# A change to a kernel

A Trainium2 kernel in Tile for eight cores. Each change is traced through the code before it is run; then its result is given, and at the end why.

## The inputs

From the reference program:

~~~python
kernel_name = 'mk_decoder_preln_d1_seqx_r4_b7de1d'
~~~

The reference program's inputs, by name, type and shape, before any split over the cores:

~~~text
x: bfloat16 [2, 512, 1024]
ctx_4096: bfloat16 [2, 1024, 1024]
L0_attn_W_in: bfloat16 [4096, 1024]
L0_attn_conv_w: bfloat16 [2048, 4]
L0_attn_conv_b: bfloat16 [2048]
L0_attn_Wx: bfloat16 [96, 2048]
L0_attn_dt_ln_w: bfloat16 [64]
L0_attn_b_ln_w: bfloat16 [16]
L0_attn_c_ln_w: bfloat16 [16]
L0_attn_Wdt: bfloat16 [2048, 64]
L0_attn_dt_bias: bfloat16 [2048]
L0_attn_A: bfloat16 [2048, 16]
L0_attn_D_param: bfloat16 [2048]
L0_attn_W_out: bfloat16 [1024, 2048]
L0_xattn_x1_scale: bfloat16 [1]
L0_xattn_x1_zp: bfloat16 [1]
L0_xattn_x2_scale: bfloat16 [1]
L0_xattn_x2_zp: bfloat16 [1]
L0_ffn_w_gate: bfloat16 [2752, 1024]
L0_ffn_w_up: bfloat16 [2752, 1024]
L0_ffn_w_down: bfloat16 [1024, 2752]
~~~

## The kernel

This version passes the check below.

~~~python
from contextlib import ExitStack
import concourse.bass as bass
import concourse.tile as tile
from concourse import mybir
from concourse.replica_groups import PhysicalAddress, logical_to_physical_core_id
from concourse.kernels.custom_comms.operand import get_peer_info
from concourse.dve_ops import TENSOR_TENSOR_REDUCE_ADD_MAX, TENSOR_TENSOR_REDUCE_MULT_MAX
BF = mybir.dt.bfloat16
F16 = mybir.dt.float16
F32 = mybir.dt.float32
U8 = mybir.dt.uint8
ALU = mybir.AluOpType
ACT = mybir.ActivationFunctionType
AX = mybir.AxisListType
ALL = [list(range(8))]
MAGIC = 1536.0
def input_shard_spec():
    q4 = ("core_b", "hbm")
    all8 = ("core_a", "core_b", "hbm")
    return {
        "x": ("core_a", None, None),
        "ctx_4096": ("core_a", None, None),
        "L0_attn_conv_w": (q4, None),
        "L0_attn_conv_b": (q4,),
        "L0_attn_Wx": (None, q4),
        "L0_attn_Wdt": (q4, None),
        "L0_attn_dt_bias": (q4,),
        "L0_attn_A": (q4, None),
        "L0_attn_D_param": (q4,),
        "L0_attn_W_out": (all8, None),
        "L0_ffn_w_gate": (all8, None),
        "L0_ffn_w_up": (all8, None),
        "L0_ffn_w_down": (all8, None),
    }
def peers(arm):
    rank = arm.logical % 8
    chip = [PhysicalAddress.from_phys(logical_to_physical_core_id(arm.logical - rank + r, arm.node_id_4), node_id=arm.node_id_4)
            for r in range(8)]
    return rank, chip, lambda a, b: get_peer_info(chip[a], chip[b]).peer_dma_mask
def to_rank0(tc, cc, sem, dst, src):
    for arm in tc.SwitchCoreId([mybir.EngineType.Pool], n=128):
        rank, chip, mask = peers(arm)
        cc.remote_dma(dst[:, rank], src, remote_sem=sem, pid=chip[0].pnc, routing_id=chip[0].rid, dma_engine_mask=mask(rank, 0))
        if rank == 0:
            cc.wait_inc(sem, sum(bin(mask(r, 0)).count("1") for r in range(8)), acquire=[dst])
def to_batch(tc, cc, sem, dst, src):
    for arm in tc.SwitchCoreId([mybir.EngineType.Pool], n=128):
        rank, chip, mask = peers(arm)
        others = [rank ^ i for i in (3, 2, 1)]
        for i, to in enumerate(others):
            cc.remote_dma(dst[:, i], src, remote_sem=sem, pid=chip[to].pnc, routing_id=chip[to].rid, dma_engine_mask=mask(rank, to))
        cc.wait_inc(sem, sum(bin(mask(r, rank)).count("1") for r in others), acquire=[dst])
def swap_in_batch(tc, cc, sem, dst, src):
    for arm in tc.SwitchCoreId([mybir.EngineType.Pool], n=128):
        rank, chip, mask = peers(arm)
        others = [rank ^ i for i in (3, 2, 1)]
        for to in others:
            cc.remote_dma(dst[:, rank], src[:, to], remote_sem=sem, pid=chip[to].pnc, routing_id=chip[to].rid, dma_engine_mask=mask(rank, to))
        cc.wait_inc(sem, sum(bin(mask(r, rank)).count("1") for r in others), acquire=[dst])
def kernel(tc: tile.TileContext, ins: dict, outs: list) -> None:
    nc = tc.nc
    V, S, G, T = nc.vector, nc.scalar, nc.gpsimd, nc.tensor
    out = outs[0]
    pid = nc.partition_id()
    q = pid % 4
    b4 = (pid // 4) * 4
    es = ExitStack()
    P = es.enter_context(tc.sbuf_pool(name="P", bufs=1))
    X_es, O_es, SC_es, PRE_es = ExitStack(), ExitStack(), ExitStack(), ExitStack()
    XP = X_es.enter_context(tc.sbuf_pool(name="XP", bufs=1, side="right"))
    DR = es.enter_context(tc.tile_pool(name="DR", bufs=1, space=bass.MemoryType.DRAM))
    psY = es.enter_context(tc.psum_pool(name="psY", bufs=2))
    psT = es.enter_context(tc.psum_pool(name="psT", bufs=2))
    PSA_es, PSB_es = ExitStack(), ExitStack()
    psa = [PSA_es.enter_context(tc.psum_pool(name="psA", bufs=4))]
    def bank(shape=(128, 512), dt=F32):
        return psa[0].tile(list(shape), dt, name="bank")
    def ybank():
        return psY.tile([128, 512], F32, name="ybank")
    def tbank(dt=BF):
        return psT.tile([128, 1024], dt, name="tbank")
    def bcast(stream, dst, src, pattern="R p f -> S p R f", kind="repeat"):
        with tc.collective(replica_groups=ALL, shared_outs=[dst], sems=1, stream=stream) as cc:
            inc = cc.remote_dma_broadcast_einops(dst, src, remote_sem=cc.sems[0], **{kind: pattern})
            cc.wait_inc(cc.sems[0], inc, acquire=[dst])
    ident = P.tile([128, 128], BF, name="ident")
    ident16 = P.tile([128, 128], F16, name="ident16")
    ones = P.tile([128, 128], BF, name="ones")
    mhalf = P.tile([128, 8], F32, name="mhalf")
    nmagic = P.tile([128, 1], F32, name="nmagic")
    pmagic = P.tile([128, 1], F32, name="pmagic")
    qs_b = P.tile([128, 4], BF, name="qs_b")
    qs = P.tile([128, 4], F32, name="qs")
    qinv = P.tile([128, 4], F32, name="qinv")
    nzp = P.tile([128, 2], F32, name="nzp")
    s12 = P.tile([128, 1], F32, name="s12")
    s11 = P.tile([128, 1], F32, name="s11")
    A_sb = P.tile([128, 4, 16], F32, name="A_sb")
    vecs = P.tile([128, 12], F32, name="vecs")
    diagD = P.tile([128, 4, 128], BF, name="diagD")
    wdtT = P.tile([64, 4, 128], BF, name="wdtT")
    dtT = P.tile([64, 512], BF, name="dtT")
    bcn = P.tile([128, 4, 32], BF, name="bcn")
    CT = P.tile([16, 512], BF, name="CT")
    u = P.tile([128, 4, 512], BF, name="u")
    gate = P.tile([128, 4, 512], BF, name="gate")
    xo = P.tile([128, 1024], BF, name="xo")
    yrecv = [P.tile([128, 8, 128], BF, name=f"yrecv{c}") for c in range(4)]
    ys = [P.tile([128, 2, 512], BF, name=f"ys{i}") for i in range(2)]
    snds = {}
    def new_snd(tag):
        snds[tag] = P.tile([128, 2816], BF, name="snd_" + tag, tag="snd", bufs=2)
    ctxq = XP.tile([128, 8, 1024], BF, name="ctxq")
    V.memset(ones[:], 1.0)
    V.memset(mhalf[:], -0.5)
    for y in ys:
        V.memset(y[:], 0.0)
    V.memset(nmagic[:], -MAGIC)
    V.memset(pmagic[:], MAGIC)
    G.affine_select(out=ident[:], in_=ones[:], compare_op=ALU.is_equal, fill=0.0, base=0,
                    pattern=[[-1, 128]], channel_multiplier=1)
    S.preload_act_table_set("silu_and_others")
    PE_E, ACT_E, DVE_E, POOL_E, SP_E = (mybir.EngineType.PE, mybir.EngineType.Activation, mybir.EngineType.DVE,
                                        mybir.EngineType.Pool, mybir.EngineType.SP)
    def keep_warm(n, ps=None):
        ps = bank()[:] if ps is None else ps
        for _ in range(n):
            m = T.matmul(ps.rearrange("p (a t) -> p a t", a=4), ones[:], ones[:].unsqueeze(1).to_broadcast([128, 4, 128]), start=True, stop=True)
        return m
    RW_es, P2_es = ExitStack(), ExitStack()
    RW = RW_es.enter_context(tc.sbuf_pool(name="RW", bufs=1, side="right"))
    raw_g = RW.tile([128, 3, 1024], BF, name="raw_g", tag="gd", bufs=1)
    raw_u = RW.tile([128, 3, 1024], BF, name="raw_u")
    R2 = P2_es.enter_context(tc.sbuf_pool(name="PRE2", bufs=1, side="right"))
    xT = R2.tile([128, 8, 512], BF, name="xT")
    wTg = R2.tile([128, 4, 8, 128], BF, name="wTg")
    raw_o = R2.tile([128, 2048], BF, name="raw_o")
    craw67 = [R2.tile([128, 1024], BF, name=f"craw{k}") for k in (6, 7)]
    R = PRE_es.enter_context(tc.sbuf_pool(name="PRE", bufs=1))
    x_sb = R.tile([128, 4, 1024], BF, name="x_sb")
    xns = [R.tile([128, 1024], BF, name=f"xn{i}") for i in range(4)]
    dconv = R.tile([128, 2, 4, 128], BF, name="dconv")
    up = [R.tile([128, 516], BF, name=f"up{c}") for c in range(4)]
    wi = [R.tile([128, 1024], BF, name=f"wi{c}") for c in range(8)]
    wT = [R.tile([128, 8, 128], BF, name=f"wT{c}") for c in range(4)]
    craw = [R.tile([128, 1024], BF, name=f"craw{k}") for k in range(6)] + craw67
    acc = [R.tile([128, 512], F32, name=f"acc{c}") for c in range(2)]
    ms_all = tc.manual_schedule(engines={PE_E, ACT_E, DVE_E, POOL_E, SP_E})
    ms_all.__enter__()
    x, W_in, ctx = ins["x"], ins["L0_attn_W_in"], ins["ctx_4096"]
    def load_x(j):
        nc.sync.dma_start(out=x_sb[:, j, :], in_=x[0, j * 128:(j + 1) * 128, :])
    def load_wi(c):
        row = (c // 4) * 2048 + (c % 4) * 128
        nc.sync.dma_start(out=wi[c][:], in_=W_in[bass.ds(q * 512 + row, 128), :])
    def load_ctx(k):
        nc.sync.dma_start(out=craw[k][:], in_=ctx[0, k * 128:(k + 1) * 128, :])
    def load_gu(raw, nm):
        nc.sync.dma_start(out=raw[:, 0:2, :], in_=ins[nm][0:256, :].rearrange("(i p) k -> p i k", p=128))
        nc.sync.dma_start(out=raw[0:88, 2, :], in_=ins[nm][256:344, :])
    cw_b = R.tile([128, 4, 4], BF, name="cw_b")
    vec_b = R.tile([12, 128], BF, name="vec_b")
    wx_b = R.tile([96, 512], BF, name="wx_b")
    wdt_b = R.tile([128, 4, 64], BF, name="wdt_b")
    A_b = R.tile([128, 4, 16], BF, name="A_b")
    bcw_b = R.tile([128, 32], BF, name="bcw_b")
    dtw_b = R.tile([64, 1], BF, name="dtw_b")
    for i in range(2):
        nc.sync.dma_start(out=x_sb[:, 0, i * 512:(i + 1) * 512], in_=x[0, 0:128, i * 512:(i + 1) * 512])
    for j in range(1, 3):
        load_x(j)
    load_wi(0)
    load_x(3)
    for c in range(1, 4):
        load_wi(c)
    nc.gpsimd.dma_start(out=cw_b[:], in_=ins["L0_attn_conv_w"].ap().rearrange("(c p) k -> p c k", p=128))
    nc.gpsimd.dma_start(out=vec_b[0:4, :], in_=ins["L0_attn_conv_b"].ap().rearrange("(c p) -> c p", p=128))
    nc.gpsimd.dma_start(out=vec_b[4:8, :], in_=ins["L0_attn_dt_bias"].ap().rearrange("(c p) -> c p", p=128))
    nc.gpsimd.dma_start(out=vec_b[8:12, :], in_=ins["L0_attn_D_param"].ap().rearrange("(c p) -> c p", p=128))
    for i, nm in enumerate(("x1_scale", "x1_zp", "x2_scale", "x2_zp")):
        nc.sync.dma_start(out=qs_b[:, i:i + 1], in_=ins["L0_xattn_" + nm][:].partition_broadcast(128))
    nc.sync.dma_start(out=wx_b[:], in_=ins["L0_attn_Wx"][:, :])
    load_ctx(0)
    load_gu(raw_g, "L0_ffn_w_gate")
    load_ctx(1)
    load_ctx(2)
    load_gu(raw_u, "L0_ffn_w_up")
    for c in range(4, 8):
        load_wi(c)
    load_ctx(3)
    load_ctx(4)
    nc.sync.dma_start(out=wdt_b[:], in_=ins["L0_attn_Wdt"].ap().rearrange("(c p) r -> p c r", p=128))
    nc.sync.dma_start(out=dtw_b[:], in_=ins["L0_attn_dt_ln_w"].ap().rearrange("(r o) -> r o", o=1))
    nc.sync.dma_start(out=bcw_b[:, 0:16], in_=ins["L0_attn_b_ln_w"][:].partition_broadcast(128))
    nc.sync.dma_start(out=bcw_b[:, 16:32], in_=ins["L0_attn_c_ln_w"][:].partition_broadcast(128))
    nc.sync.dma_start(out=A_b[:], in_=ins["L0_attn_A"].ap().rearrange("(c p) n -> p c n", p=128))
    load_ctx(5)
    def pow_rs(mv, pool, tag, s2=None):
        ve = pool.tile([128, 1], F32, name="ve" + tag)
        if s2 is None:
            V.tensor_scalar(ve[:], mv[:, 1:2], 1e-5, None, op0=ALU.add)
        else:
            V.tensor_scalar(ve[:], mv[:, 1:2], 1e-5, s2, op0=ALU.add, op1=ALU.mult)
        rs = pool.tile([128, 1], F32, name="rs" + tag)
        G.tensor_tensor(rs[:], ve[:], mhalf[:, 0:1], op=ALU.pow)
        return rs
    lst = [R.tile([128, 2, 6], F32, name=f"stx{j}") for j in range(4)]
    lmv = [R.tile([128, 2], F32, name=f"mvx{j}") for j in range(4)]
    lrs = [None] * 4
    a1 = R.tile([128, 4], F32, name="a1")
    def bn(j, i):
        V.bn_stats(lst[j][:, i, :], x_sb[:, j, i * 512:(i + 1) * 512])
    def fin(j):
        V.bn_aggr(lmv[j][:], lst[j][:])
        lrs[j] = pow_rs(lmv[j], R, f"x{j}")
    def norm_x(j):
        if j == 2:
            V.tensor_scalar(xns[j][:], x_sb[:, j, :], a1[:, 1:2], lrs[j][:], op0=ALU.add, op1=ALU.mult)
        else:
            V.tensor_scalar(xns[j][:], x_sb[:, j, :], lmv[j][:, 0:1], lrs[j][:], op0=ALU.subtract, op1=ALU.mult)
    def t_x(j, eng):
        pt = psY.tile([128, 1024], BF, name="ybank")
        for k in range(8):
            T.transpose(pt[:, k * 128:(k + 1) * 128], xns[j][:, k * 128:(k + 1) * 128], ident[:])
        return lambda: eng(xT[:, :, j * 128:(j + 1) * 128], pt[:].rearrange("p (k t) -> p k t", k=8))
    def t_wi(c, eng):
        pt = tbank()
        for k in range(8):
            T.transpose(pt[:, k * 128:(k + 1) * 128], wi[c][:, k * 128:(k + 1) * 128], ident[:])
        dst = wT[c][:] if c < 4 else wTg[:, c - 4, :, :]
        return lambda: eng(dst.rearrange("p k t -> p (k t)"), pt[:])
    pin = {}
    def inproj(c, hf):
        if hf == 0:
            pin[c] = bank()
        for k in range(8):
            T.matmul(pin[c][:, hf * 256:(hf + 1) * 256], wT[c][:, k, :], xT[:, k, hf * 256:(hf + 1) * 256],
                     start=(k == 0), stop=(k == 7))
    def evac_up(c, a=0, b=512):
        S.copy(up[c][:, 4 + a:4 + b], pin[c][:, a:b])
    def conv_s(c, a):
        S.activation(acc[c][:, a:a + 256], up[c][:, 1 + a:257 + a], ACT.Copy, scale=cw[:, c, 0:1])
    def conv_v(c, a, k):
        o = acc[c][:, a:a + 256]
        V.scalar_tensor_tensor(o, up[c][:, 1 + k + a:257 + k + a], cw[:, c, k:k + 1], o, op0=ALU.mult, op1=ALU.add)
    def absmax(am, i, p, w):
        V.tensor_reduce(am[0:w, i:i + 1], p, axis=AX.X, op=ALU.max, apply_absolute_value=True)
    def scale_fin(am, n, w, tag):
        if n > 1:
            V.tensor_reduce(am[0:w, n:n + 1], am[0:w, 0:n], axis=AX.X, op=ALU.max)
        a = am[0:w, n:n + 1] if n > 1 else am[0:w, 0:1]
        sw = RW.tile([128, 1], F32, name="sw" + tag)
        V.tensor_scalar(sw[0:w, :], a, 1.0 / 127.0, 1e-8, op0=ALU.mult, op1=ALU.max)
        iw = RW.tile([128, 1], F32, name="iw" + tag)
        V.reciprocal(iw[0:w, :], sw[0:w, :])
        return sw, iw
    GU = ((0, 128), (128, 128), (256, 88))
    DCH = ((0, 1024), (1024, 2048), (2048, 2752))
    am_g = [RW.tile([128, 1], F32, name=f"amg{i}") for i in range(3)]
    am_d = RW.tile([128, 8], F32, name="amd")
    scales = {}
    def absmax_gu(raw, am, i):
        absmax(am[i], 0, raw[0:GU[i][1], i, :], GU[i][1])
    t16 = {}
    am_at = (0, 4, 2)
    am_h = RW.tile([128, 6], F32, name="amh")
    G.memset(am_h[:], 0.0)
    def amu_half(i):
        V.tensor_reduce(am_h[:, i:i + 1], raw_u[:, i // 2, i % 2 * 512:i % 2 * 512 + 512], axis=AX.X, op=ALU.max,
                        apply_absolute_value=True)
    def amu2_half(i):
        V.tensor_reduce(am_h[0:88, 2 + i:3 + i], raw_u[0:88, 2, i * 512:i * 512 + 512], axis=AX.X, op=ALU.max,
                        apply_absolute_value=True)
    def amu1_half(i):
        V.tensor_reduce(am_h[:, 4 + i:5 + i], raw_u[:, 1, i * 512:i * 512 + 512], axis=AX.X, op=ALU.max,
                        apply_absolute_value=True)
    for c in range(4):
        V.memset(up[c][:, 0:4], 0.0)
    keep_warm(12)
    S.activation(xns[2][:], x_sb[:, 2, :], ACT.Copy, accum_out=a1[:, 0:1])
    bn(0, 0)
    bn(0, 1)
    fin(0)
    bn(1, 0)
    bn(1, 1)
    G.tensor_scalar(a1[:, 1:2], a1[:, 0:1], -1.0 / 1024, 0.0, op0=ALU.mult, op1=ALU.add)
    fin(1)
    norm_x(0)
    cw = R.tile([128, 2, 4], F32, name="cw")
    V.tensor_copy(cw[:], cw_b[:, 0:2, :])
    S.activation(xns[2][:], x_sb[:, 2, :], ACT.Square, bias=a1[:, 1:2], accum_out=a1[:, 2:3])
    norm_x(1)
    V.tensor_scalar(a1[:, 3:4], a1[:, 2:3], 1.0 / 1024, 1e-5, op0=ALU.mult, op1=ALU.add)
    lrs[2] = R.tile([128, 1], F32, name="rsx2")
    G.tensor_tensor(lrs[2][:], a1[:, 3:4], mhalf[:, 0:1], op=ALU.pow)
    t_wi(0, S.copy)()
    keep_warm(1)
    t_x(0, V.tensor_copy)()
    t_x(1, V.tensor_copy)()
    t_wi(1, S.copy)()
    t_wi(2, S.copy)()
    norm_x(2)
    bn(3, 0)
    bn(3, 1)
    fin(3)
    G.affine_select(out=dconv[:], in_=cw_b[:, 2:4, :].unsqueeze(3).to_broadcast([128, 2, 4, 128]),
                    compare_op=ALU.is_equal, fill=0.0, base=0, pattern=[[0, 2], [0, 4], [-1, 128]], channel_multiplier=1)
    inproj(0, 0)
    evac_up(0, 0, 256)
    conv_s(0, 0)
    ex2 = t_x(2, S.copy)
    V.tensor_copy(qs[:], qs_b[:])
    V.reciprocal(qinv[:], qs[:])
    ex2()
    norm_x(3)
    V.tensor_scalar(nzp[:, 0:1], qs[:, 1:2], -1.0, None, op0=ALU.mult)
    V.tensor_scalar(nzp[:, 1:2], qs[:, 3:4], -1.0, None, op0=ALU.mult)
    t_wi(3, S.copy)()
    inproj(1, 0)
    evac_up(1, 0, 256)
    conv_s(1, 0)
    wxT = R.tile([128, 4, 96], BF, name="wxT")
    pt = tbank()
    T.transpose(pt[:, 0:12], vec_b[:], ident[0:12, 0:12])
    for c in range(4):
        T.transpose(pt[:, 128 + c * 96:128 + (c + 1) * 96], wx_b[:, c * 128:(c + 1) * 128], ident[0:96, 0:96])
    S.copy(wxT[:].rearrange("p c t -> p (c t)"), pt[:, 128:512])
    def silu_u(c, a, b, src):
        S.activation(u[:, c, a:b], src[:, a:b], ACT.Silu, bias=vecs[:, c:c + 1])
    inproj(2, 0)
    conv_v(0, 0, 1)
    absmax_gu(raw_g, am_g, 0)
    V.tensor_copy(vecs[:], pt[:, 0:12])
    conv_v(0, 0, 2)
    t_x(3, S.copy)()
    conv_v(0, 0, 3)
    for k in (1, 2, 3):
        conv_v(1, 0, k)
    inproj(3, 0)
    inproj(0, 1)
    silu_u(0, 0, 256, acc[0][:])
    evac_up(0, 256, 512)
    conv_s(0, 256)
    inproj(1, 1)
    evac_up(1, 256, 512)
    conv_s(1, 256)
    silu_u(1, 0, 256, acc[1][:])
    V.tensor_mul(s12[:], qs[:, 0:1], qs[:, 2:3])
    V.tensor_mul(s11[:], qs[:, 0:1], qs[:, 0:1])
    is12 = P.tile([128, 1], F32, name="is12")
    V.reciprocal(is12[:], s12[:])
    def ctx_quant(k, both=True):
        q8 = R.tile([128, 1024], U8, name="q8c", bufs=2)
        G.tensor_scalar(q8[:], craw[k][:], qinv[:, 2:3], qs[:, 3:4], op0=ALU.mult, op1=ALU.add)
        def finish():
            G.tensor_scalar(ctxq[:, k, :], q8[:], 1.0, nzp[:, 1:2], op0=ALU.mult, op1=ALU.add)
        if both:
            finish()
        return finish
    def conv_pe(c):
        pc = ybank()
        for k in range(4):
            T.matmul(pc[:], dconv[:, c - 2, k, :], up[c][:, 1 + k:513 + k], start=(k == 0), stop=(k == 3))
        return pc
    def quant_g(i, stage):
        r0, w = GU[i]
        if stage == 0:
            scales["g", i] = scale_fin(am_g[i], 1, w, f"g{i}")
            return
        sw, iw = scales["g", i]
        if stage == 1:
            t16[i] = R.tile([128, 1024], F16, name="t16", bufs=2)
            V.tensor_scalar(t16[i][0:w, :], raw_g[0:w, i, :], iw[0:w, :], MAGIC, op0=ALU.mult, op1=ALU.add)
        else:
            V.tensor_scalar(raw_g[0:w, i, :], t16[i][0:w, :], MAGIC, sw[0:w, :], op0=ALU.subtract, op1=ALU.mult)
    absmax_gu(raw_g, am_g, 1)
    for c, k in ((0, 1), (0, 2), (0, 3), (1, 1), (1, 2), (1, 3)):
        conv_v(c, 256, k)
    ctx_quant(0)
    G.affine_select(out=diagD[:], in_=vecs[:, 8:12].unsqueeze(2).to_broadcast([128, 4, 128]),
                    compare_op=ALU.is_equal, fill=0.0, base=0, pattern=[[0, 4], [-1, 128]], channel_multiplier=1)
    for k in range(1, 4):
        ctx_quant(k)
    inproj(2, 1)
    evac_up(2)
    inproj(3, 1)
    evac_up(3)
    pc2 = conv_pe(2)
    pc3 = conv_pe(3)
    silu_u(0, 256, 512, acc[0][:])
    silu_u(2, 0, 512, pc2[:])
    silu_u(1, 256, 512, acc[1][:])
    silu_u(3, 0, 512, pc3[:])
    for i in range(2):
        amu_half(i)
    absmax_gu(raw_g, am_g, 2)
    pw = bank()
    def pw_mm(i, c):
        for j in range(4):
            T.matmul(pw[:, j * 96:(j + 1) * 96], u[:, c, j * 128:(j + 1) * 128], wxT[:, c, :],
                     start=(i == 0 and j == 0), stop=(i == 3 and j == 3))
    pw_mm(0, 0)
    eg = t_wi(4, S.copy)
    pw_mm(1, 2)
    pw_mm(2, 1)
    pw_mm(3, 3)
    eg()
    part = R.tile([128, 384], BF, name="part")
    V.tensor_copy(part[:], pw[:, 0:384])
    recv = R.tile([128, 3, 384], BF, name="recv")
    with tc.collective(replica_groups=ALL, shared_outs=[recv[:]], sems=1, stream="ssm") as cc:
        to_batch(tc, cc, cc.sems[0], recv[:], part[:])
    ctx_quant(4)
    finish_5 = ctx_quant(5, False)
    def gate_mm(c, ps, k0=0, k1=8):
        for k in range(k0, k1):
            T.matmul(ps[:], wTg[:, c, k, :], xT[:, k, :], start=(k == 0), stop=(k == 7))
    def gate_silu(c, ps):
        return S.activation(gate[:, c, :], ps[:], ACT.Silu)
    pg0 = bank()
    e5 = t_wi(5, S.copy)
    e5()
    e6 = t_wi(6, S.copy)
    gate_mm(0, pg0, 0, 4)
    e6()
    t_wi(7, S.copy)()
    py = [ybank(), None, None, None]
    T.matmul(py[0][:], diagD[:, 0, :], u[:, 0, :], start=True, stop=False)
    quant_g(0, 0)
    quant_g(1, 0)
    for i in range(2):
        quant_g(i, 1)
    nmsw = R.tile([128, 2], F32, name="nmsw")
    V.tensor_scalar(nmsw[:, 0:1], scales["g", 0][0][:], -MAGIC, None, op0=ALU.mult)
    quant_g(1, 2)
    amu1_half(0)
    amu1_half(1)
    amu2_half(0)
    amu = RW.tile([128, 9], F32, name="amu")
    def u_scales(i):
        if i == 0:
            V.tensor_reduce(amu[:, 0:3], am_h[:].rearrange("p (i k) -> p i k", k=2), axis=AX.X, op=ALU.max)
        elif i == 1:
            V.tensor_scalar(amu[:, 3:6], amu[:, 0:3], 1.0 / 127.0, 1e-8, op0=ALU.mult, op1=ALU.max)
        else:
            V.reciprocal(amu[:, 6:9], amu[:, 3:6])
            for b in range(3):
                k = am_at[b] // 2
                scales["u", b] = (amu[:, 3 + k:4 + k], amu[:, 6 + k:7 + k])
    def dequant_g(i):
        S.activation(raw_g[:, i, :], t16[i][:], ACT.Identity, bias=nmsw[:, i:i + 1], scale=scales["g", i][0][:])
    bcw = R2.tile([128, 32], F32, name="bcw")
    dtw = R.tile([64, 1], F32, name="dtw")
    V.tensor_copy(dtw[:], dtw_b[:])
    pss = bank()
    for r in range(4):
        T.matmul(pss[:, 0:384], ident[:], recv[:, r - 1, :] if r else part[:],
                 start=(r == 0), stop=(r == 3))
    pt = tbank()
    for c in range(4):
        T.transpose(pt[0:64, c * 128:(c + 1) * 128], wdt_b[:, c, :], ident[:])
    gate_mm(0, pg0, 4, 8)
    keep_warm(6)
    pss3 = pss[:, 0:384].rearrange("p (j f) -> p j f", j=4)
    sq = R2.tile([128, 4, 96], F32, name="sq")
    S.activation(sq[:].rearrange("p j f -> p (j f)"), pss[:, 0:384], ACT.Square)
    dequant_g(0)
    gate_silu(0, pg0)
    ms = R2.tile([128, 12], F32, name="ms")
    V.tensor_reduce(ms[:, 0:4], sq[:, :, 0:64], axis=AX.X, op=ALU.add)
    V.tensor_scalar(ms[:, 0:4], ms[:, 0:4], 1.0 / 64, 1e-6, op0=ALU.mult, op1=ALU.add)
    rss = R2.tile([128, 12], F32, name="rss")
    G.tensor_tensor(rss[:, 0:4], ms[:, 0:4], mhalf[:, 0:4], op=ALU.pow)
    V.tensor_reduce(ms[:, 4:12].rearrange("p (j h) -> p j h", j=4),
                    sq[:, :, 64:96].rearrange("p j (h n) -> p j h n", h=2), axis=AX.X, op=ALU.add)
    V.tensor_scalar(ms[:, 4:12], ms[:, 4:12], 1.0 / 16, 1e-6, op0=ALU.mult, op1=ALU.add)
    G.tensor_tensor(rss[:, 4:12], ms[:, 4:12], mhalf[:], op=ALU.pow)
    finish_5()
    V.tensor_scalar(wdtT[:].rearrange("p c t -> p (c t)"), pt[0:64, 0:512], dtw[:], None, op0=ALU.mult)
    quant_g(2, 0)
    V.tensor_copy(bcw[:], bcw_b[:])
    V.tensor_copy(ident16[:], ident[:])
    V.tensor_copy(A_sb[:], A_b[:])
    dtn = R2.tile([128, 4, 64], BF, name="dtn")
    V.tensor_tensor(dtn[:], pss3[:, :, 0:64], rss[:, 0:4].unsqueeze(2).to_broadcast([128, 4, 64]), op=ALU.mult)
    ptd = tbank()
    for j in range(4):
        T.transpose(ptd[0:64, j * 128:(j + 1) * 128], dtn[:, j, :], ident[:])
    keep_warm(2)
    quant_g(2, 1)
    V.tensor_copy(dtT[:], ptd[0:64, 0:512])
    quant_g(2, 2)
    PRE_es.close()
    WG = es.enter_context(tc.sbuf_pool(name="WG", bufs=1, reuse_waits="tile"))
    SC = SC_es.enter_context(tc.sbuf_pool(name="SC", bufs=1, reuse_waits="tile"))
    dB = SC.tile([128, 4, 16, 128], BF, name="dB")
    dl = [SC.tile([128, 512], F32, name=f"dl{c}") for c in range(4)]
    duT = [SC.tile([128, 4, 128], BF, name=f"duT{c}") for c in range(4)]
    Cb = SC.tile([128, 16, 512], BF, name="Cb")
    wg = WG.tile([128, 8, 8 * 344], BF, name="wg")
    def delta_mm(c, ps):
        T.matmul(ps[:], wdtT[:, c, :], dtT[:], start=True, stop=True)
        return ps
    def softplus(c, ps, a=0, b=512):
        S.activation(dl[c][:, a:b], ps[:, a:b], ACT.Softplus, bias=vecs[:, 4 + c:5 + c])
    def make_du(c, eng):
        du = u[:, 0, :]
        eng.tensor_tensor(du, dl[c][:], u[:, c, :], op=ALU.mult)
        return du
    def trans_du(c, du):
        pt = tbank()
        for j in range(4):
            T.transpose(pt[:, j * 128:(j + 1) * 128], du[:, j * 128:(j + 1) * 128], ident[:])
        return duT[c][:].rearrange("p j d -> p (j d)"), pt[:, 0:512]
    S.preload_act_table_set("softplus")
    dp0 = delta_mm(0, psT.tile([128, 512], F32, name="tbank"))
    for a in (0, 256):
        softplus(0, dp0, a, a + 256)
    S.preload_act_table_set("exp_and_others")
    sc = R2.tile([128, 4, 2, 16], F32, name="sc")
    V.tensor_tensor(sc[:], rss[:, 4:12].rearrange("p (j h) -> p j h", j=4).unsqueeze(3).to_broadcast([128, 4, 2, 16]),
                    bcw[:].rearrange("p (h n) -> p h n", h=2).unsqueeze(1).to_broadcast([128, 4, 2, 16]), op=ALU.mult)
    V.tensor_tensor(bcn[:], pss3[:, :, 64:96], sc[:].rearrange("p j h n -> p j (h n)"), op=ALU.mult)
    ptc = tbank()
    for j in range(4):
        T.transpose(ptc[0:16, j * 128:(j + 1) * 128], bcn[:, j, 16:32], ident[:])
    def make_dB(n):
        G.affine_select(out=dB[:, :, n, :], in_=bcn[:, :, n:n + 1].to_broadcast([128, 4, 128]),
                        compare_op=ALU.is_equal, fill=0.0, base=0, pattern=[[0, 4], [-1, 128]], channel_multiplier=1)
    def dve_dB(n):
        V.tensor_tensor(dB[:, :, n, :], ident[:].unsqueeze(1).to_broadcast([128, 4, 128]),
                        bcn[:, :, n:n + 1].to_broadcast([128, 4, 128]), op=ALU.mult)
    dAs = [SC.tile([128, 2, 512], F32, name=f"dA{i}") for i in range(3)]
    for dA in dAs:
        G.memset(dA[:, :, 0:1], 0.0)
    for n in range(0, 11):
        make_dB(n)
    du0 = gate[:, 3, :]
    ptu = [tbank(), bank((128, 1024), BF)]
    for i, p in enumerate(ptu):
        k = 0
        V.tensor_tensor(du0[:, i * 256:(i + 1) * 256], dl[0][:, i * 256:(i + 1) * 256], u[:, 0, i * 256:(i + 1) * 256], op=ALU.mult)
        for j in (2 * i, 2 * i + 1):
            T.transpose(p[:, k + j % 2 * 128:k + (j % 2 + 1) * 128], du0[:, j * 128:(j + 1) * 128], ident[:])
    keep_warm(2, ybank()[:])
    V.tensor_copy(CT[:], ptc[0:16, 0:512])
    for i, p in enumerate(ptu):
        V.tensor_copy(duT[0][:, 2 * i:2 * i + 2, :].rearrange("p j d -> p (j d)"), p[:, 0:256])
    amu2_half(1)
    cdram = DR.tile([16, 512], BF, name="cdram")
    nc.sync.dma_start(out=cdram[:], in_=CT[:])
    for n0, n1 in ((0, 2), (2, 4), (4, 8), (8, 12), (12, 16)):
        nc.sync.dma_start(out=Cb[:, n0:n1, :], in_=cdram[n0:n1, :].partition_broadcast(128))
    nc.sync.dma_start(out=raw_o[:], in_=ins["L0_attn_W_out"][:, :])
    load_ctx(6)
    load_ctx(7)
    nc.sync.dma_start(out=xo[:], in_=x[0, bass.ds(q * 128, 128), :])
    ms_all.__exit__(None, None, None)
    hs = {}
    def exp_dA(c, n, dA, k):
        S.activation(dA[:, k, 1:512], dl[c][:, 1:512], ACT.Exp, scale=A_sb[:, c, n:n + 1])
    def step(c, n):
        apart = (c, n) == (0, 0)
        pbs, dA = [], [dAs[(c * 16 + n) // 2 % 3]] * 2
        if apart:
            dA[1] = dAs[2]
        h = SC.tile([128, 2, 512], BF, name=f"h{c}_{n}", tag="h", bufs=4)
        for k in range(2):
            if k == 0 or apart:
                pb = psB.tile([128, 2, 512], F32, name="pb")
                if (c, n) not in ((0, 0), (3, 12), (3, 14)):
                    for a in range(2):
                        T.matmul(pb[:, a, 0:256].rearrange("p (a t) -> p a t", a=2), ident[:], ones[:].unsqueeze(1).to_broadcast([128, 2, 128]), start=True, stop=True)
            pbs.append(pb)
            for j in range(4):
                T.matmul(pb[:, k, j * 128:(j + 1) * 128], duT[c][:, j, :], dB[:, j, n + k, :], start=True, stop=True)
            exp_dA(c, n + k, dA[k], k)
            hs[c, n + k] = h, k
        if n == 0 and c:
            py[c] = ybank()
            T.matmul(py[c][:], diagD[:, c, :], u[:, c, :], start=True, stop=False)
        return pbs, dA, h
    def scan(pbs, dA, h, k=None):
        f = lambda t: t[:].rearrange("p a t -> p (a t)") if k is None else t[:, k, :]
        V.tensor_tensor_scan(f(h), f(dA[k or 0]), f(pbs[k or 0]), 0.0, op0=ALU.mult, op1=ALU.add)
    def times_c(c, n, eng, two=False):
        h, k = hs[c, n]
        h = h[:] if two else h[:, k, :]
        eng.tensor_tensor(h, h, Cb[:, n:n + 2, :] if two else Cb[:, n, :], op=ALU.mult)
    def add_y(c, n):
        h, k = hs[c, n]
        T.matmul(py[c][:], ident[:], h[:, k, :], start=False, stop=(n == 15))
    def finish_c(c):
        y = ys[c % 2]
        yv = y[:, bass.ds(pid // 4, 1), :].rearrange("p a t -> p (a t)")
        if c in (1, 2):
            half = duT[0][:].rearrange("p j d -> p (j d)")
            S.activation(half, py[c][:], ACT.Copy, scale=0.5)
            last_y = V.tensor_tensor(yv, half, gate[:, c, :], op=ALU.mult)
        elif c:
            last_y = V.scalar_tensor_tensor(yv, py[c][:], 0.5, gate[:, c, :], op0=ALU.mult, op1=ALU.mult)
        else:
            last_y = V.tensor_tensor(yv, py[c][:], gate[:, c, :], op=ALU.mult)
        return last_y
    def send_y(c):
        if c == 3:
            with tc.collective(replica_groups=ALL, shared_outs=[yrecv[3][:]], sems=1, stream="y") as cc:
                swap_in_batch(tc, cc, cc.sems[0], yrecv[3][:], ys[1][:].rearrange("p a (s t) -> p (a s) t", s=4))
            return
        bcast("y", yrecv[c][:], ys[c % 2][:].rearrange("p a (s t) -> p (a s) t", s=4), "R p S f -> S p R f", "rearrange")
    gps = {}
    def gate_part(c, k0):
        if k0 == 0:
            gps[c] = ybank()
        gate_mm(c, gps[c], k0, k0 + 2)
    th = [R2.tile([128, 512], BF, name=f"th{i}") for i in range(2)]
    def gate_tanh(c):
        S.activation(th[c % 2][:], gps[c][:], ACT.Tanh, scale=0.5)
    def gate_fin(c):
        V.scalar_tensor_tensor(gate[:, c, :], th[c % 2][:], 1.0, gps[c][:], op0=ALU.add, op1=ALU.mult)
    dps = {}
    def deltas():
        for c in (1, 2):
            dps[c] = delta_mm(c, psT.tile([128, 512], F32, name="tbank"))
    def visit():
        S.preload_act_table_set("softplus")
        softplus(1, dps[1])
        dps[3] = delta_mm(3, psT.tile([128, 512], F32, name="tbank"))
        softplus(2, dps[2])
        softplus(3, dps[3])
        S.preload_act_table_set("exp_and_others")
    q8w = RW.tile([128, 1024], mybir.dt.int8, name="q8w")
    raw_d = []
    def quant1(raw, w, kk, key):
        S.activation(q8w[0:w, 0:kk], raw, ACT.Copy, scale=scales[key][1][0:w, :])
    def quant2(raw, w, kk, key):
        S.activation(raw, q8w[0:w, 0:kk], ACT.Copy, scale=scales[key][0][0:w, :])
    def trans_gu(raw, tag, i):
        if i == 0:
            new_snd(tag)
        r0, w = GU[i]
        pt = tbank()
        for k in range(8):
            T.transpose(pt[:, k * 128:k * 128 + w], raw[0:w, i, k * 128:(k + 1) * 128], ident[0:w, 0:w])
        sv = snds[tag][:, 0:2752].rearrange("p (k o) -> p k o", k=8)
        return lambda: S.copy(sv[:, :, r0:r0 + w], pt[:].rearrange("p (k o) -> p k o", k=8)[:, :, 0:w])
    def trans_o(k0):
        if k0 == 0:
            new_snd("o")
        pt = tbank()
        for k in range(8):
            T.transpose(pt[:, k * 128:(k + 1) * 128], raw_o[:, (k0 + k) * 128:(k0 + k + 1) * 128], ident[:])
        return lambda: S.copy(snds["o"][:, k0 * 128:(k0 + 8) * 128], pt[:])
    q8r = R2.tile([128, 1024], U8, name="q8r")
    def ctx_a(k):
        S.activation(q8r[:], craw[k][:], ACT.Identity, bias=qs[:, 3:4], scale=qinv[:, 2:3])
    def ctx_b(k):
        S.activation(ctxq[:, k, :], q8r[:], ACT.Identity, bias=nzp[:, 1:2])
    def load_d():
        raw_d.append(RW.tile([128, 3072], BF, name="raw_d", tag="gd", bufs=1))
        nc.sync.dma_start(out=raw_d[0][:, 0:2752], in_=ins["L0_ffn_w_down"][:, :])
    def trans_d(k0):
        if k0 == 0:
            new_snd("d")
            G.memset(snds["d"][64:128, 21 * 128:22 * 128], 0.0)
        sd = snds["d"]
        pt = tbank()
        nk = min(8, 22 - k0)
        for k in range(nk):
            w = min(128, 2752 - (k0 + k) * 128)
            T.transpose(pt[0:w, k * 128:(k + 1) * 128], raw_d[0][:, (k0 + k) * 128:(k0 + k) * 128 + w], ident[:])
        if k0 + nk == 22:
            def evac():
                S.copy(sd[:, k0 * 128:21 * 128], pt[:, 0:(nk - 1) * 128])
                S.copy(sd[0:64, 21 * 128:22 * 128], pt[0:64, (nk - 1) * 128:nk * 128])
            return evac
        else:
            S.copy(sd[:, k0 * 128:(k0 + nk) * 128], pt[:, 0:nk * 128])
    holder = {}
    def open_out():
        P2_es.close()
        O = O_es.enter_context(tc.sbuf_pool(name="O", bufs=1, side="right", reuse_waits="tile"))
        holder["wout"] = O.tile([128, 8, 16, 128], BF, name="wout")
    def send_wout():
        wout_f = holder["wout"][:].rearrange("p r k o -> p r (k o)")
        if True:
            bcast("wo", wout_f, snds["o"][:, 0:2048])
    def send_wg():
        if True:
            bcast("wg", wg[:], snds["g"][:, 0:2752])
    po = []
    PO = ((0, 512), (512, 768), (768, 1024))
    def open_po():
        i = len(po)
        po.append((psY if i == 2 else psT).tile([128, 512], F32, name="ybank" if i == 2 else "tbank"))
        a, b = PO[i]
        T.matmul(po[i][:, 0:b - a], ident[:], xo[:, a:b], start=True, stop=False)
    def out_proj(c, i):
        a, b = PO[i]
        for s in range(4):
            T.matmul(po[i][:, 0:b - a].rearrange("p (r o) -> p r o", o=128),
                     yrecv[c][:, bass.ds(b4 + s, 1), :].rearrange("p a t -> p (a t)"),
                     holder["wout"][:, a // 128:b // 128, s * 4 + c, :], start=False, stop=(c == 3 and s == 3))
    AMD = ((0, 480), (480, 1456), (1456, 2432), (2432, 2752))
    def amd(i):
        absmax(am_d, i, raw_d[0][:, AMD[i][0]:AMD[i][1]], 128)
    def out_proj3(j, pieces=(0, 1, 2)):
        s = (pid + j) % 4
        if j:
            y = yrecv[3][:, bass.ds(b4 + s, 1), :]
        else:
            y = ys[1][:].rearrange("p a (s t) -> p (a s) t", s=4)[:, bass.ds(pid, 1), :]
        for i in pieces:
            a, b = PO[i]
            T.matmul(po[i][:, 0:b - a].rearrange("p (r o) -> p r o", o=128), y.rearrange("p a t -> p (a t)"),
                     holder["wout"][:, a // 128:b // 128, bass.ds(s * 4 + 3, 1), :].rearrange("p r a o -> p r (a o)"), start=False, stop=(j == 3))
    dus = {}
    def du_a(c):
        dus[c] = make_du(c, G)
    def du_b(c):
        S.copy(*tds[c])
    tds = {}
    def du_t(c):
        tds[c] = trans_du(c, dus[c])
    later = {}
    def put(key, f):
        later[key] = f()
    def run(key):
        later.pop(key)()
    acts = {}
    def at(c, n, f, *a):
        acts.setdefault((c, n), []).append(lambda: f(*a))
    def quant_u(i, f):
        w = GU[i][1]
        f(raw_u[0:w, i, :], w, 1024, ("u", i))
    for i in range(3):
        at(0, 8 + 2 * i, u_scales, i)
    at(0, 6, deltas)
    at(0, 8, visit)
    at(0, 9, du_a, 1)
    at(0, 13, du_t, 1)
    at(0, 15, du_b, 1)
    for g, k in ((1, 1), (2, 10), (3, 25)):
        for i in range(4):
            at(*divmod(k + ((0, 0, 2, 4)[i] if g == 1 else min(i, 2)), 16), gate_part, g, 2 * i)
        at(*divmod(k + (5 if g == 1 else 3), 16), gate_tanh, g)
        at(*divmod(k + (6 if g == 1 else 4), 16), gate_fin, g)
    for i in range(3):
        k = (10, 14, 16)[i]
        at(*divmod(k, 16), put, f"g{i}", lambda i=i: trans_gu(raw_g, "g", i))
        at(*divmod(k + 2, 16), run, f"g{i}")
    at(1, 4, send_wg)
    at(1, 3, du_a, 2)
    at(1, 9, du_t, 2)
    at(1, 14, du_b, 2)
    for i in range(2):
        at(1, 3 + 2 * i, put, f"o{i}", lambda i=i: trans_o(8 * i))
        at(1, 5 + 2 * i, run, f"o{i}")
    at(1, 6, ctx_a, 6)
    at(1, 9, ctx_b, 6)
    at(1, 11, ctx_a, 7)
    at(1, 13, ctx_b, 7)
    at(2, 1, du_a, 3)
    at(2, 7, du_t, 3)
    at(2, 13, du_b, 3)
    at(2, 2, open_out)
    at(2, 4, send_wout)
    for i in range(3):
        k = 34 + 5 * i
        at(*divmod(k, 16), quant_u, i, quant1)
        at(*divmod(k + 2, 16), quant_u, i, quant2)
        at(*divmod(k + 5, 16), put, f"u{i}", lambda i=i: trans_gu(raw_u, "u", i))
        at(*divmod(k + 8, 16), run, f"u{i}")
    for n in (4, 5, 11):
        at(3, n, open_po)
    at(1, 10, load_d)
    for c, ns in enumerate(((7, 9, 11), (8, 11, 12), (13, 14, 15))):
        for i in range(3):
            at(3, ns[i], out_proj, c, i)
    for n in range(11, 16):
        at(0, n - 6, make_dB, n)
    on_dve = {(0, 5), (3, 13), (3, 15)}
    LAG = 6
    PSA_es.close()
    psB = PSB_es.enter_context(tc.psum_pool(name="psB", bufs=2))
    waiting = []
    def dve_c():
        while waiting:
            times_c(*waiting.pop(0), V)
    with tc.manual_schedule(engines={PE_E, ACT_E, DVE_E, POOL_E}):
        for i in range(0, 64, 2):
            c, n = divmod(i, 16)
            t = step(c, n)
            for k in range(2):
                for f in acts.get((c, n + k), ()):
                    f()
            singles = i in (0, 62)
            pool_c = [k for k in range(2) if (c, n + k) not in on_dve]
            if singles:
                for k in range(2):
                    scan(*t, k)
                    if k in pool_c:
                        times_c(c, n + k, G)
                    dve_c()
                    if k not in pool_c:
                        waiting.append((c, n + k))
            else:
                scan(*t)
                if len(pool_c) == 2:
                    times_c(c, n, G, two=True)
                else:
                    for k in pool_c:
                        times_c(c, n + k, G)
                dve_c()
                waiting += [(c, n + k) for k in range(2) if k not in pool_c]
            for k in range(2):
                if i + k >= LAG:
                    add_y(*divmod(i + k - LAG, 16))
            if 0 < c < 4 and n == (0, 4, 8, 6)[c]:
                finish_c(c - 1)
            if 0 < c < 4 and n == (0, 14, 14, 6)[c]:
                send_y(c - 1)
        dve_c()
        pw = psB.tile([128, 2, 512], F32, name="pb")
        for i in range(64, 64 + LAG):
            add_y(*divmod(i - LAG, 16))
            if i < 66:
                keep_warm(1, pw[:, 0, :])
        amd(0)
        last_y = finish_c(3)
        send_y(3)
        out_proj3(0)
        keep_warm(2, pw[:, 0, :])
        S.preload_act_table_set("silu_and_others")
    PSB_es.close()
    psa[0] = es.enter_context(tc.psum_pool(name="psA2", bufs=4))
    SC_es.close()
    ms_post = tc.manual_schedule(engines={PE_E, ACT_E, DVE_E, POOL_E})
    ms_post.__enter__()
    with tc.issue_after(last_y.ins):
        for i in (1, 2):
            amd(i)
    for i in range(3):
        for j in range(1, 4):
            out_proj3(j, (i,))
    keep_warm(10)
    WU = es.enter_context(tc.sbuf_pool(name="WU", bufs=1, reuse_waits="tile"))
    wu = WU.tile([128, 8, 2752], BF, name="wu", offset=0)
    bcast("wu", wu[:], snds["u"][:, 0:2752])
    Q = es.enter_context(tc.sbuf_pool(name="Q", bufs=1, reuse_waits="tile"))
    x1 = Q.tile([128, 1024], F32, name="x1")
    st = Q.tile([128, 3, 6], F32, name="st2")
    for i, p in enumerate((po[0][:], po[1][:, 0:256], po[2][:, 0:256])):
        V.bn_stats(st[:, i, :], p)
    mv = Q.tile([128, 2], F32, name="mv2")
    V.bn_aggr(mv[:], st[:])
    rs = pow_rs(mv, Q, "2", s11[:])
    nb2 = Q.tile([128, 2], F32, name="nb2")
    V.tensor_scalar(nb2[:, 1:2], mv[:, 0:1], -1.0, None, op0=ALU.mult)
    amd(3)
    V.tensor_reduce(am_d[:, 4:5], am_d[:, 0:4], axis=AX.X, op=ALU.max)
    V.tensor_scalar(nb2[:, 0:1], nb2[:, 1:2], rs[:], qs[:, 1:2], op0=ALU.mult, op1=ALU.add)
    xq8 = Q.tile([128, 1024], U8, name="xq8")
    xq = Q.tile([128, 1024], BF, name="xq", tag="xi")
    xqT = Q.tile([128, 1024], BF, name="xqT", tag="xT")
    def transposes(src, k0, n, dt, idt, pt):
        for k in range(n):
            T.transpose(pt[:, k * 128:(k + 1) * 128], src[:, (k0 + k) * 128:(k0 + k + 1) * 128], idt[:])
        return pt[:, 0:n * 128]
    def transpose_xq(a, b):
        return transposes(xq, a // 128, (b - a) // 128, BF, ident, bank((128, 1024), BF))
    def quant_xq8(eng, a, b):
        src = po[max(a // 256 - 1, 0)][:, a % 512 if a < 512 else 0:][:, 0:b - a]
        if eng is V:
            V.tensor_scalar(xq8[:, a:b], src, rs[:], nb2[:, 0:1], op0=ALU.mult, op1=ALU.add)
        else:
            S.activation(xq8[:, a:b], src, ACT.Identity, bias=nb2[:, 0:1], scale=rs[:])
    def quant_xq(eng, a, b):
        if eng is V:
            V.tensor_scalar(xq[:, a:b], xq8[:, a:b], qs[:, 1:2], None, op0=ALU.subtract)
        else:
            S.activation(xq[:, a:b], xq8[:, a:b], ACT.Identity, bias=nzp[:, 0:1])
    pts = {}
    qa, qb, qc, qd = (V, 0, 256), (V, 256, 512), (S, 512, 768), (S, 768, 1024)
    def trans_xq(eng, a, b):
        pts[a] = transpose_xq(a, b)
    def evac_xq(eng, a, b):
        (V.tensor_copy if eng is V else S.copy)(xqT[:, a:b], pts[a])
    quant_xq8(*qa)
    V.tensor_scalar(am_d[:, 5:6], am_d[:, 4:5], 1.0 / 127.0, 1e-8, op0=ALU.mult, op1=ALU.max)
    quant_xq8(*qc)
    quant_xq(*qa)
    V.reciprocal(am_d[:, 6:7], am_d[:, 5:6])
    scales["d"] = (am_d[:, 5:6], am_d[:, 6:7])
    quant_xq8(*qb)
    quant_xq8(*qd)
    trans_xq(*qa)
    evac_xq(*qa)
    quant_xq(*qc)
    quant_xq(*qb)
    quant_xq(*qd)
    trans_xq(*qc)
    evac_xq(*qc)
    q8d = Q.tile([128, 1024], mybir.dt.int8, name="q8d")
    for a, b in DCH:
        G.tensor_scalar(q8d[:, 0:b - a], raw_d[0][:, a:b], scales["d"][1], 0.0, op0=ALU.mult, op1=ALU.add)
        G.tensor_scalar(raw_d[0][:, a:b], q8d[:, 0:b - a], scales["d"][0], 0.0, op0=ALU.mult, op1=ALU.add)
    def evac_magic(eng, dst, src):
        if eng is V:
            V.tensor_scalar(dst, src, MAGIC, None, op0=ALU.subtract)
        else:
            S.activation(dst, src, ACT.Identity, bias=nmagic[:])
    xx = Q.tile([128, 1028], F32, name="x2")
    junk = Q.tile([128, 256], F32, name="junk")
    halves = (xx[:, 0:512], xx[:, 512:1024])
    mm = Q.tile([128, 16], F32, name="mm")
    st = Q.tile([128, 21], F32, name="st3")
    for i in range(3):
        V.memset(st[:, 3 * i:3 * i + 1], 256.0)
    parts = ((0, 256), (256, 512), (512, 768), (768, 896), (896, 1024))
    xh = [halves[a // 512][:, a % 512:a % 512 + b - a] for a, b in parts]
    def add_x1(i, ps):
        a, b = parts[i]
        V.custom_op(TENSOR_TENSOR_REDUCE_ADD_MAX, out=xh[i], in0=ps[:, 0:b - a], in1=x1[:, a:b], s0=-3.0e38, s1=s12[:],
                    accum_out=mm[:, 8 + i:9 + i])
    def min_x2(i):
        V.tensor_reduce(xx[:, 1024 + i:1025 + i], xh[i], axis=AX.X, op=ALU.min)
    def act_stats(i):
        S.activation(junk[:], xh[i], ACT.Identity, scale=1.0 / 256, accum_out=st[:, 3 * i + 1:3 * i + 2])
        S.activation(junk[:], xh[i], ACT.Square, scale=-1.0, bias=st[:, 3 * i + 1:3 * i + 2], accum_out=st[:, 3 * i + 2:3 * i + 3])
    pss = {}
    def x2_mm(i, ks):
        a, b = parts[i]
        if i not in pss:
            pss[i] = psY.tile([128, 512], F32, name="ybank") if i == 0 else bank()
        for k in ks:
            T.matmul(pss[i][:, 0:b - a], xqT[:, k * 128:(k + 1) * 128], ctxq[:, k, a:b], start=(k == 0), stop=(k == 7))
    x2_mm(0, (0, 1))
    trans_xq(*qd)
    trans_xq(*qb)
    evac_xq(*qd)
    evac_xq(*qb)
    for (u0, u1), p in zip(PO, po):
        S.activation(x1[:, u0:u1], p[:, 0:u1 - u0], ACT.Copy, scale=is12[:])
    x2_mm(1, (0, 1))
    for i in (0, 1):
        x2_mm(i, (4, 5, 2, 3, 6, 7))
    for i in range(5):
        if i > 1:
            x2_mm(i, range(8))
        ps = pss[i]
        if i == 4:
            min_x2(2)
        add_x1(i, ps)
        if i < 3:
            act_stats(i)
        if i < 2:
            min_x2(i)
    for i in (3, 4):
        V.bn_stats(st[:, 6 * i - 9:6 * i - 3], xh[i])
    for k0 in (0, 8):
        trans_d(k0)
    late_d = trans_d(16)
    keep_warm(2)
    mv = Q.tile([128, 2], F32, name="mv3")
    V.tensor_reduce(mm[:, 3:4], mm[:, 8:13], axis=AX.X, op=ALU.max)
    V.tensor_reduce(mm[:, 4:5], xx[:, 768:1027], axis=AX.X, op=ALU.min)
    V.bn_aggr(mv[:], st[:])
    ve = Q.tile([128, 1], F32, name="ve3")
    V.tensor_scalar(ve[:], mv[:, 1:2], 1e-5, 1e-16, op0=ALU.add, op1=ALU.mult)
    rs8 = Q.tile([128, 1], F32, name="rs3")
    G.tensor_tensor(rs8[:], ve[:], mhalf[:, 0:1], op=ALU.pow)
    V.tensor_tensor(mm[:, 5:6], mv[:, 0:1], mm[:, 3:4], op=ALU.subtract)
    c3 = Q.tile([128, 4], F32, name="c3")
    V.tensor_scalar(c3[:, 0:1], mv[:, 0:1], -1.0, None, op0=ALU.mult)
    V.tensor_scalar(mm[:, 5:6], mm[:, 5:6], -1e-30, None, op0=ALU.min)
    O_es.close()
    RW_es.close()
    X_es.close()
    O2 = es.enter_context(tc.sbuf_pool(name="O2", bufs=1, side="right", reuse_waits="tile"))
    wd = O2.tile([128, 8, 22 * 128], BF, name="wd")
    V.tensor_scalar(mm[:, 6:7], mm[:, 4:5], mv[:, 0:1], mm[:, 5:6], op0=ALU.subtract, op1=ALU.min)
    ix = Q.tile([128, 1], F32, name="ix3")
    V.reciprocal(ix[:], mm[:, 6:7])
    a3 = Q.tile([128, 2], F32, name="a3")
    V.scalar_tensor_tensor(a3[:, 0:1], ix[:], -127.0, rs8[:], op0=ALU.mult, op1=ALU.min)
    V.tensor_scalar(a3[:, 1:2], c3[:, 0:1], a3[:, 0:1], MAGIC, op0=ALU.mult, op1=ALU.add)
    x16 = Q.tile([128, 1024], F16, name="x16")
    xiT = Q.tile([128, 1024], BF, name="xiT", tag="xT")
    x3 = ((V, 0, 256, halves[0][:, 0:256]), (V, 256, 512, halves[0][:, 256:512]), (S, 512, 1024, halves[1]))
    for eng, a, b, src in x3:
        if eng is V:
            V.tensor_scalar(x16[:, a:b], src, a3[:, 0:1], a3[:, 1:2], op0=ALU.mult, op1=ALU.add)
        else:
            S.activation(x16[:, a:b], src, ACT.Identity, bias=a3[:, 1:2], scale=a3[:, 0:1])
    for eng, a, b in ((V, 0, 256), (V, 256, 512), (S, 512, 768), (V, 768, 1024)):
        pt = bank((128, 1024), F16)
        evac_magic(eng, xiT[:, a:b], transposes(x16, a // 128, (b - a) // 128, F16, ident16, pt))
    late_d()
    bcast("wd", wd[:], snds["d"][:])
    sx = Q.tile([128, 1], F32, name="sx3")
    V.tensor_tensor(mm[:, 7:8], mm[:, 6:7], rs8[:], op=ALU.mult)
    V.tensor_scalar(sx[:], mm[:, 7:8], -1e-8 / 127.0, 1e-8, op0=ALU.mult, op1=ALU.max)
    h = O2.tile([128, 2752], BF, name="hh")
    nsx = Q.tile([128, 1], F32, name="nsx")
    V.tensor_scalar(nsx[:], sx[:], -1.0, None, op0=ALU.mult)
    hm = Q.tile([128, 11], F32, name="hm")
    def ffn_gate(r, a, b):
        pg = bank()
        for k in range(8):
            T.matmul(pg[:, a:b], xiT[:, k * 128:(k + 1) * 128], wg[:, r, k * 344 + a:k * 344 + b], start=(k == 0), stop=(k == 7))
        sgm = Q.tile([128, 344], F32, name="sgm", bufs=2)
        S.activation(sgm[:, a:b], pg[:, a:b], ACT.Silu, scale=sx[:])
        return sgm
    sgms = [ffn_gate(r, 0, 344) for r in range(2)]
    for r, a, b in [(r, 0, 344) for r in range(7)] + [(7, 0, 232), (7, 232, 344)]:
        sgm = sgms[r] if r < 2 else ffn_gate(r, a, b)
        pu = bank()
        for k in range(8):
            T.matmul(pu[:, a:b], xiT[:, k * 128:(k + 1) * 128], wu[:, r, k * 344 + a:k * 344 + b], start=(k == 0), stop=(k == 7))
        hr = h[:, r * 344 + a:r * 344 + b]
        if r < 7:
            V.scalar_tensor_tensor(hr, pu[:, a:b], sx[:], sgm[:, a:b], op0=ALU.mult, op1=ALU.mult)
            V.tensor_reduce(hm[:, r:r + 1], hr, axis=AX.X, op=ALU.max, apply_absolute_value=True)
        else:
            for dst, sc, i in ((hr, sx, 7), (junk[:, 0:b - a], nsx, 8)):
                i += 2 if a else 0
                V.custom_op(TENSOR_TENSOR_REDUCE_MULT_MAX, out=dst, in0=pu[:, a:b], in1=sgm[:, a:b], s0=-3.0e38, s1=sc[:],
                            accum_out=hm[:, i:i + 1])
    keep_warm(6)
    hmj = Q.tile([128, 11], F32, name="hmj")
    sh = Q.tile([128, 1], F32, name="sx4")
    V.tensor_scalar(hmj[:], hm[:], 1.0 / 127.0, 1e-8, op0=ALU.mult, op1=ALU.max, accum_out=sh[:])
    ih = Q.tile([128, 1], F32, name="ix4")
    V.reciprocal(ih[:], sh[:])
    h16 = O2.tile([128, 2816], F16, name="h16")
    G.memset(h16[:, 2752:2816], MAGIC)
    hT = O2.tile([128, 22 * 128], BF, name="hT")
    o = Q.tile([128, 1024], BF, name="o", tag="xi")
    of = out.rearrange("b t d -> (b t) d").rearrange("(r p) d -> p r d", p=128)
    def quant_h(eng, a, b):
        if eng is V:
            V.tensor_scalar(h16[:, a:b], h[:, a:b], ih[:], MAGIC, op0=ALU.mult, op1=ALU.add)
        else:
            S.activation(h16[:, a:b], h[:, a:b], ACT.Identity, bias=pmagic[:], scale=ih[:])
    HG = ((0, 2), (2, 6), (6, 10), (10, 14), (14, 18), (18, 22))
    def trans_h(i):
        k0, k1 = HG[i]
        p = transposes(h16, k0, k1 - k0, F16, ident16, tbank(F16))
        evac_magic(S if i in (2, 4) else V, hT[:, k0 * 128:k1 * 128], p)
    def down(ps, c0, w, ks):
        r0, n = c0 // 128, w // 128
        for k in ks:
            T.matmul(ps[:, 0:w].rearrange("p (r o) -> p r o", r=n), hT[:, k * 128:(k + 1) * 128],
                     wd[:, r0:r0 + n, k * 128:(k + 1) * 128], start=(k == 0), stop=(k == 21))
    ps0 = bank()
    for eng, a, b in ((V, 0, 256), (S, 1024, 2048), (V, 256, 1024)):
        quant_h(eng, a, b)
    trans_h(0)
    trans_h(1)
    quant_h(V, 2048, 2752)
    for i in range(6):
        down(ps0, 0, 256, range(*HG[i]))
        if i + 2 < 6:
            trans_h(i + 2)
    ms_post.__exit__(None, None, None)
    og = [t.rearrange("p (r o) -> p r o", r=8) for t in (
        u[:].rearrange("p c t -> p (c t)"), gate[:].rearrange("p c t -> p (c t)"), snds["u"][:, 0:2048], snds["d"][:, 0:2048])]
    with tc.collective(replica_groups=ALL, shared_outs=og, sems=5, stream="out") as cc:
        for f, (c0, w) in enumerate(((0, 256), (256, 256), (512, 256), (768, 128), (896, 128))):
            ps = ps0 if f == 0 else bank()
            if f:
                down(ps, c0, w, range(22))
            if f == 4:
                done = bank()
                T.matmul(done[:, 0:16], hT[:, 0:128], wd[:, 0, 0:16], start=True, stop=True)
            cs = slice(c0, c0 + w)
            V.scalar_tensor_tensor(o[:, cs], ps[:, 0:w], sh[:], halves[c0 // 512][:, c0 % 512:c0 % 512 + w], op0=ALU.mult, op1=ALU.add)
            oc = og[c0 // 256][:, :, c0 % 256:c0 % 256 + w]
            to_rank0(tc, cc, cc.sems[f], oc, o[:, cs])
            if f < 2:
                nc.scalar.dma_start(out=of[:, :, c0:c0 + w], in_=og[f])
    with tc.manual_schedule(engines={ACT_E}):
        S.copy(mm[:, 0:1], done[:, 0:1])
        S.copy(mm[:, 1:2], mm[:, 0:1])
        nc.scalar.dma_start(out=of[:, :, 512:768], in_=og[2])
    nc.sync.dma_start(out=of[:, :, 768:1024], in_=og[3])
    es.close()
~~~

## The check

Each version is built for the chip and then run in the instruction-level simulator with its race detector on. The run must end, and the outputs must be finite and agree with the reference within bounds. A version can fail by a data race, a semaphore race, a deadlock, NaN or inf, wrong values, a read of memory that it has not written, or a refusal by the build. The simulator fills memory that was never written with NaN and refuses most reads of bytes that still belong to an earlier tile. Tile gives a tile its slot at its first write; tiles of one tag take their slots in the order in which the code first writes them, while other ready work may be reordered; a deadlock over slots is found when the kernel is built.

## Change 1, to the kernel above

~~~diff
--- before.py
+++ after.py
@@ -46,14 +46,14 @@
 def to_batch(tc, cc, sem, dst, src):
     for arm in tc.SwitchCoreId([mybir.EngineType.Pool], n=128):
         rank, chip, mask = peers(arm)
-        others = [rank ^ i for i in (3, 2, 1)]
-        for i, to in enumerate(others):
-            cc.remote_dma(dst[:, i], src, remote_sem=sem, pid=chip[to].pnc, routing_id=chip[to].rid, dma_engine_mask=mask(rank, to))
+        others = [rank ^ i for i in ((2, 3, 1) if rank % 2 else (3, 2, 1))]
+        for to in others:
+            cc.remote_dma(dst[:, (rank ^ to) - 1], src, remote_sem=sem, pid=chip[to].pnc, routing_id=chip[to].rid, dma_engine_mask=mask(rank, to))
         cc.wait_inc(sem, sum(bin(mask(r, rank)).count("1") for r in others), acquire=[dst])
 def swap_in_batch(tc, cc, sem, dst, src):
     for arm in tc.SwitchCoreId([mybir.EngineType.Pool], n=128):
         rank, chip, mask = peers(arm)
-        others = [rank ^ i for i in (3, 2, 1)]
+        others = [rank ^ i for i in ((2, 3, 1) if rank % 2 else (3, 2, 1))]
         for to in others:
             cc.remote_dma(dst[:, rank], src[:, to], remote_sem=sem, pid=chip[to].pnc, routing_id=chip[to].rid, dma_engine_mask=mask(rank, to))
         cc.wait_inc(sem, sum(bin(mask(r, rank)).count("1") for r in others), acquire=[dst])
~~~

### Trace

1. Hunk, first part: in `to_batch` the peer list becomes `rank ^ i for i in ((2, 3, 1) if rank % 2 else (3, 2, 1))`, and the destination slot goes from `dst[:, i]` to `dst[:, (rank ^ to) - 1]`. It touches `recv` ([128, 3, 384] bf16), `part` and the semaphore of stream "ssm". Second part: in `swap_in_batch` only the peer order changes on odd ranks. It touches `yrecv[3]`, `ys[1]` and the last semaphore of stream "y". Shapes, tags and pools stay.

2. Slot values in `to_batch`. Since `to = rank ^ i`, `rank ^ to` equals i, so the slot is i - 1, from {0, 1, 2}. Rank 0 (even): to 3 at slot 2, to 2 at slot 1, to 1 at slot 0. Rank 1 (odd, 2,3,1): to 3 at slot 1, to 2 at slot 2, to 0 at slot 0. Rank 7: to 5 at slot 1, to 4 at slot 2, to 6 at slot 0. No index leaves the middle dimension of 3. In XOR with 1, 2 or 3 bit 2 is untouched, so peers stay inside ranks 0-3 or 4-7.

3. Can two senders now hit one slot of a receiver? Receiver 3 gets from rank 0 (xor 3) slot 2, from rank 1 (xor 2) slot 1, from rank 2 (xor 1) slot 0. Receiver 0 gets from 3 slot 2, from 2 slot 1, from 1 slot 0. Had the slot still been the loop position, rank 0's first send and rank 1's first send would both write slot 0 of rank 3; the new index depends on the XOR alone, so the three writers land in three slots. All 1152 elements per partition of `recv` are written.

4. Does the reader care which slot holds whom? The reader is `T.matmul(pss[:, 0:384], ident[:], recv[:, r - 1, :] if r else part[:], start=(r == 0), stop=(r == 3))` for r 0 to 3. It adds slots 0, 1 and 2 through the same identity matrix with nothing keyed to a peer. Slots 0 and 2 exchange sources on every rank, which alters only the order of fp32 additions of bf16 parts. Ranks of a batch already added in different orders before, since each starts from its own `part`. The change is a last-bit fp32 effect.

5. The semaphore of "ssm": the wait is `sum(bin(mask(r, rank)).count("1") for r in others)`. `others` on odd ranks is the same set in another order, and a sum ignores order. Rank 3 waits for masks of 1, 0, 2; those ranks each send it exactly one DMA with `mask(r, 3)`. Could a partial count pass the wait? The wait is the full total of all three senders, so no slot may be missing, whichever arrives first. The Trainium skill says that an intermediate DMA count does not tell which bytes have landed; here only the full total is awaited, and `acquire=[dst]` covers the whole of `recv`.

6. Order across ranks: on the first send rank 0 and rank 1 both go to 3, and ranks 2 and 3 both to 1; on the second 0 and 1 go to 2, and 2 and 3 to 0. Is there a circular wait? In each arm the three `remote_dma` calls precede the only `wait_inc`, so no send waits in the printed code for the data of a peer. Two senders on one receiver write disjoint columns and add to one semaphore, as three did in flight before. The Trainium skill warns of remote writes beside crossbar transposes; the kernel's DMAs contain no transpose. The readiness handshake is inside the collective, and its lines are not printed.

7. `swap_in_batch`: the source is `src[:, to]` and the destination `dst[:, rank]`, neither tied to position. Rank 1 sends `src[:, 3]`, then `src[:, 2]`, then `src[:, 0]`, each to slot 1 of its receiver. Rank 5 sends columns 7, 6, 4 to slot 5. The set of (column, receiver, slot) triples equals that of the old order. `out_proj3` with j = 1 to 3 reads `bass.ds(b4 + s, 1)`, keyed by sender rank, and j = 0 reads the local `ys[1]`. The total awaited is again order-free.

8. Legality: the arms now differ in the `recv` slot at equal positions. Arms already differed in `dst[:, rank]` in `swap_in_batch`, with plain Python integers resolved per arm; the slot is likewise an integer, and shape [128, 384] matches `part`.

9. Weighing: the riskiest new access is the write `dst[:, (rank ^ to) - 1]` under unequal peer orders. It is closed by the XOR slot being unique per sender and by the full-sum wait. What remains is the unprinted inside of the collective. The forecast is a pass.

Verdict before the run: it passes the check (chance of passing: 94 in 100).

### Result

The version passed the check.

## Why change 1 passed

A near version failed with a data race:

~~~text
concourse.bass_interp.WorkerRaceCondition: Worker process crashed during simulation: 3 (exit code 1), 4 (exit code 1), 5 (exit code 1), 6 (exit code 1)
Worker 3 raised bass_rust.RaceCondition: Multi-core race on recv_565: prior op issued by core 0, current op issued by core 1 (detected on core 2)
WRITE(recv_565) without proper synchronization with prior op WRITE(recv_565) that updates collective_0_88 to 16, but this WRITE only waited on collective_0_88 >= 0.
[cut]
~~~

From that version to this one:

~~~diff
--- before.py
+++ after.py
@@ -48,6 +48,6 @@
         rank, chip, mask = peers(arm)
         others = [rank ^ i for i in ((2, 3, 1) if rank % 2 else (3, 2, 1))]
-        for i, to in enumerate(others):
-            cc.remote_dma(dst[:, i], src, remote_sem=sem, pid=chip[to].pnc, routing_id=chip[to].rid, dma_engine_mask=mask(rank, to))
+        for to in others:
+            cc.remote_dma(dst[:, (rank ^ to) - 1], src, remote_sem=sem, pid=chip[to].pnc, routing_id=chip[to].rid, dma_engine_mask=mask(rank, to))
         cc.wait_inc(sem, sum(bin(mask(r, rank)).count("1") for r in others), acquire=[dst])
 def swap_in_batch(tc, cc, sem, dst, src):
~~~

The place where it could most easily have broken is the slot of `recv` that each sender picks. With `others` in order 2, 3, 1 on odd ranks and 3, 2, 1 on even ranks, position in the list no longer identifies a sender. `dst[:, (rank ^ to) - 1]` does: at one receiver the three peers have XOR 3, 2 and 1, so they take slots 2, 1 and 0. The reader adds all three slots through `ident`, so which peer sits where changes only the order of the fp32 additions.

The near version wrote `dst[:, i]`. On core 2, core 0 (XOR 2, second in its list) and core 1 (XOR 3, second in its list) then both write slot 1, and nothing writes slot 0. That is the pair in the message: two WRITEs to `recv_565`, by cores 0 and 1, detected on core 2, the later waiting only for `collective_0_88 >= 0`.

The deciding rule, from the code and message: two remote writes by different senders to the same bytes need an order, and the `wait_inc` here gives the senders of this one exchange none, since it declares a count on which this core's later accesses of `recv` depend. That count is a sum over the same set of peers, so the reordering leaves it unchanged.

The trace in hindsight. The forecast was right. Step 3 decided it: it showed that the XOR gives each sender its own slot and named the fault of the loop position, rank 0 and rank 1 both on slot 0 of rank 3. The message shows the same fault on core 2; by the code it falls on slot 1 there. Recounted: the peers and slots of steps 2 and 3, the 1152 elements, the receivers of step 6 and the columns of step 7 all hold. Steps 6 and 9 leave the unprinted inside of the collective open; the pass settles that for the simulator, not for the chip.

To carry over. When senders of one exchange get different peer orders, check that the destination slot is computed from the sender-receiver pair and not from the loop position: list the slots that each receiver gets and see that none repeats or is missing.
